# A change to a kernel

A Trainium2 kernel in raw Bass. Each change is traced through the code before it is run; then its result is given, and at the end why.

## The inputs

From the reference program:

~~~python
kernel_name = 'mk_conv_seq_d2_conv_nchw1024_r2_0e93b4'
~~~

The reference program's inputs, by name, type and shape:

~~~text
x: float32 [16, 512, 32, 32]
L0_conv_w1: float32 [32, 64, 144]
L0_conv_b1: float32 [2048]
L0_conv_w2: float32 [32, 16, 64]
L0_conv_b2: float32 [512]
L1_conv_theta_w: float32 [128, 512]
L1_conv_theta_b: float32 [128]
L1_conv_phi_w: float32 [128, 512]
L1_conv_phi_b: float32 [128]
L1_conv_g_w: float32 [128, 512]
L1_conv_g_b: float32 [128]
L1_conv_w_w: float32 [512, 128]
L1_conv_w_b: float32 [512]
L1_conv_bn_gamma: float32 [512]
L1_conv_bn_beta: float32 [512]
L1_conv_bn_mean: float32 [512]
L1_conv_bn_var: float32 [512]
~~~

## The kernel

This version passes the check below.

~~~python
import concourse.bass as bass
from concourse import mybir
from contextlib import ExitStack
F32 = mybir.dt.float32
F32R = mybir.dt.float32r
ALU = mybir.AluOpType
ACT = mybir.ActivationFunctionType
AX = mybir.AxisListType
P = 128
BATCH, CHANNELS, SIDE = 16, 512, 32
PIXELS = SIDE * SIDE
PITCH = SIDE + 2
PADDED = PITCH * PITCH
BLOCKS = CHANNELS // P
HALF = PIXELS // 2
HALF_ROWS = SIDE // 2
HIDDEN, MODEL_CH, WINDOW = 64, 16, 144
MODELS = 32
GROUPS = BLOCKS
PAIRS = 4
SLOTS = 2 * GROUPS
GROUP_CHUNKS = 9
SHIFTS = [(0, 0)] + [(r, c) for r in (-1, 0, 1) for c in (-1, 0, 1) if (r, c) != (0, 0)]
QBLOCKS = PIXELS // P
QUARTER = 2 * P
QUARTERS = PIXELS // QUARTER
ROWS_HELD = 4
ARRIVAL = (1, 3, 0, 2)
BY_VECTOR = 2
BN_EPS = 1e-5
def conv_attention(nc, x, w1_rows, w2_t, proj_t, ww, per_channel, out):
    with ExitStack() as ctx:
        def sb(name, shape, dt=F32):
            return ctx.enter_context(nc.sbuf_tensor(name, shape, dt))
        def sem(name):
            return ctx.enter_context(nc.semaphore(name))
        xp = sb("xp", [P, BLOCKS, PADDED])
        xp_hi = sb("xp_hi", [P, BLOCKS, PADDED], F32R)
        xp_lo = sb("xp_lo", [P, BLOCKS, PADDED], F32R)
        x1 = sb("x1", [P, BLOCKS, PIXELS])
        x1_hi = sb("x1_hi", [P, BLOCKS, PIXELS], F32R)
        x1_lo = sb("x1_lo", [P, BLOCKS, PIXELS], F32R)
        hidden = sb("hidden", [P, PAIRS, HALF])
        w_first = sb("w_first", [P, GROUPS, PAIRS, HIDDEN])
        w_last = sb("w_last", [P, GROUPS, PAIRS, HIDDEN])
        w_mid_hi = sb("w_mid_hi", [P, GROUPS, PAIRS, P], F32R)
        w_mid_lo = sb("w_mid_lo", [P, GROUPS, PAIRS, P], F32R)
        w2s = sb("w2s", [P, GROUPS * PAIRS, 2 * MODEL_CH])
        wp_hi = sb("wp_hi", [P, 3, BLOCKS, P], F32R)
        wp_lo = sb("wp_lo", [P, 3, BLOCKS, P], F32R)
        ww_hi = sb("ww_hi", [P, CHANNELS], F32R)
        ww_lo = sb("ww_lo", [P, CHANNELS], F32R)
        tp_hi = sb("tp_hi", [P, 2, PIXELS], F32R)
        tp_lo = sb("tp_lo", [P, 2, PIXELS], F32R)
        g_hi = sb("g_hi", [P, QBLOCKS, P], F32R)
        g_lo = sb("g_lo", [P, QBLOCKS, P], F32R)
        probs = sb("probs", [P, 2, PIXELS])
        pt_hi = sb("pt_hi", [P, QBLOCKS, QUARTER], F32R)
        pt_lo = sb("pt_lo", [P, QBLOCKS, QUARTER], F32R)
        y_hi = sb("y_hi", [P, QUARTER], F32R)
        y_lo = sb("y_lo", [P, QUARTER], F32R)
        ident = sb("ident", [P, P])
        columns = sb("columns", [P, per_channel.shape[1]])
        b1s, b2s, pbs = columns[:, 0:16], columns[:, 16:20], columns[:, 20:23]
        bn = columns[:, 23:43].rearrange("p (v k) -> p v k", v=5)
        inv = sb("inv", [P, BLOCKS])
        shift = sb("shift", [P, BLOCKS])
        bn_a = sb("bn_a", [P, BLOCKS])
        bn_b = sb("bn_b", [P, BLOCKS])
        neg_max = sb("neg_max", [P, 2])
        row_sum = sb("row_sum", [P, ROWS_HELD])
        row_inv = sb("row_inv", [P, ROWS_HELD])
        hidden_halves = hidden[:, :, :].rearrange("p q n -> p (q n)").rearrange("p (s n) -> p s n", s=2)
        softmax_rows = [probs[:, 0, :], probs[:, 1, :], hidden_halves[:, 0, :], hidden_halves[:, 1, :]]
        g_t = hidden_halves[:, 1, :]
        def stage(n, a):
            whole = isinstance(n, int) and n == 0
            return softmax_rows[a if whole else min(a, 2)]
        mid_raw = x1[:, 0:2, :].rearrange("p k n -> p (k n)").rearrange("p (g q m) -> p g q m", g=GROUPS, q=PAIRS)
        wp_raw = x1[:, 2:4, :].rearrange("p k n -> p (k n)")[:, 0:3 * BLOCKS * P].rearrange(
            "p (w k o) -> p w k o", w=3, k=BLOCKS)
        ww_raw = x1[:, 3, PIXELS - BLOCKS * P:PIXELS].rearrange("p (k o) -> p k o", k=BLOCKS)
        ps = ctx.enter_context(nc.psum_tensor("ps", [P, 8, HALF], F32))
        BANK_T, BANK_Y, BANK_DX = 4, 6, 7
        def y_bank(j):
            return BANK_Y + j % 2
        def z_bank(j, v):
            return y_bank(j + 1 - v)
        score_banks = [ps[:, 0:2, :], ps[:, 2:4, :]]
        def padded(t, k):
            return t[:, k, :].rearrange("p (h w) -> p h w", w=PITCH)
        padded_all = xp[:, :, :].rearrange("p k (h w) -> p k h w", w=PITCH)
        def shifted(t, chunk, half):
            dr, dc = SHIFTS[chunk // BLOCKS]
            r0 = 1 + dr + HALF_ROWS * half
            return padded(t, chunk % BLOCKS)[:, r0:r0 + HALF_ROWS, 1 + dc:1 + dc + SIDE]
        def inside(t, k):
            return padded(t, k)[:, 1:1 + SIDE, 1:1 + SIDE]
        w_mid_loaded = sem("w_mid_loaded")
        w_l0_loaded = sem("w_l0_loaded")
        w_l1_loaded = sem("w_l1_loaded")
        borders_zero = sem("borders_zero")
        w_mid_zero = sem("w_mid_zero")
        weights_zero = sem("weights_zero")
        ident_zero = sem("ident_zero")
        ident_ready = sem("ident_ready")
        w_mid_rounded = sem("w_mid_rounded")
        w_mid_split = sem("w_mid_split")
        wp_rounded = sem("wp_rounded")
        wp_split = sem("wp_split")
        bn_step = sem("bn_step")
        var_ready = sem("var_ready")
        std_ready = sem("std_ready")
        ww_scaled = sem("ww_scaled")
        ww_transposed = sem("ww_transposed")
        ww_rounded = sem("ww_rounded")
        ww_split = sem("ww_split")
        x_loaded = [sem(f"x_loaded_{a}") for a in range(BLOCKS)]
        xp_copied = sem("xp_copied")
        xp_rounded = sem("xp_rounded")
        xp_split_odd = sem("xp_split_odd")
        xp_split_even = sem("xp_split_even")
        hidden_summed = sem("hidden_summed")
        hidden_ready = sem("hidden_ready")
        dx_summed = sem("dx_summed")
        x1_ready = sem("x1_ready")
        x1_rounded = sem("x1_rounded")
        x1_split = sem("x1_split")
        projected = sem("projected")
        proj_biased = sem("proj_biased")
        tp_split = sem("tp_split")
        scored = sem("scored")
        max_found = sem("max_found")
        exp_done = sem("exp_done")
        inv_done = sem("inv_done")
        normalized = sem("normalized")
        transposed = sem("transposed")
        t_rounded = sem("t_rounded")
        t_split = sem("t_split")
        y_summed = sem("y_summed")
        y_rounded = sem("y_rounded")
        y_split = sem("y_split")
        z_summed = sem("z_summed")
        out_added = sem("out_added")
        stored = [sem("stored_0"), sem("stored_1")]
        TH, PH, G = 0, 1, 2
        PROJECTIONS = [(0, TH, 4), (0, PH, 5), (1, PH, 4), (0, G, 5), (1, G, 4), (1, TH, 6)]
        TP_ORDER = [p[:2] for p in PROJECTIONS if p[1] != G]
        def proj_step(half, w):
            return [p[:2] for p in PROJECTIONS].index((half, w))
        T_PER = 2 * (QBLOCKS + 1)
        block = ctx.enter_context(nc.Block())
        @block.sync
        def _(sp):
            def load_x(n, a):
                k = ARRIVAL[a]
                sp.dma_start(stage(n, a), x[n, k * P:(k + 1) * P, :]).then_inc(x_loaded[a], 16)
            def load_first_blocks(n):
                sp.wait_ge(transposed, (n - 1) * T_PER)
                load_x(n, 0)
                load_x(n, 1)
            def store_quarter(n, j):
                sp.wait_ge(out_added, n * 8 + 2 * j + 2)
                sp.dma_start(out[n, :, j * QUARTER:(j + 1) * QUARTER].rearrange("(k p) n -> p k n", p=P),
                             x1[:, :, j * QUARTER:(j + 1) * QUARTER]).then_inc(stored[j // 2], 16)
            def batch(n, has_next, has_second):
                if has_next:
                    sp.wait_ge(dx_summed, n * SLOTS + SLOTS)
                    load_x(n + 1, 2)
                    sp.wait_ge(xp_copied, (n + 1) * BLOCKS + 3)
                    load_x(n + 1, 3)
                for j in range(QUARTERS):
                    store_quarter(n, j)
                if has_second:
                    load_first_blocks(n + 2)
            load_x(0, 0)
            load_x(0, 1)
            rows = w1_rows.rearrange("(g r) d -> r g d", g=GROUPS)
            sp.wait_ge(w_mid_zero, 1)
            for q in range(PAIRS):
                at, cut = 2 * P * q, 32 * q + 16
                sp.dma_start(mid_raw[0:cut, :, q, 0:HIDDEN], rows[at + P:at + P + cut]).then_inc(w_mid_loaded, 16)
                sp.dma_start(mid_raw[cut:P, :, q, HIDDEN:P], rows[at + P + cut:at + 2 * P]).then_inc(w_mid_loaded, 16)
            load_x(0, 2)
            load_x(0, 3)
            sp.wait_ge(weights_zero, 1)
            for q in range(PAIRS):
                at = 2 * P * q
                sp.dma_start(w_first[32 * q:P, :, q, :], rows[at + 32 * q:at + P]).then_inc(w_l0_loaded, 16)
                sp.dma_start(w_last[0:32 * q + 32, :, q, :],
                             rows[at + 2 * P:at + 2 * P + 32 * q + 32]).then_inc(w_l0_loaded, 16)
            for half in range(2):
                sp.dma_start(w2s[half * HIDDEN:(half + 1) * HIDDEN, :, half * MODEL_CH:(half + 1) * MODEL_CH],
                             w2_t[half].rearrange("m d c -> d m c")).then_inc(w_l0_loaded, 16)
            sp.dma_start(columns[:, :], per_channel).then_inc(w_l0_loaded, 16)
            for w in range(3):
                sp.dma_start(wp_raw[:, w, :, :], proj_t[w].rearrange("(k p) o -> p k o", p=P)).then_inc(w_l1_loaded, 16)
            sp.dma_start(ww_raw, ww.rearrange("(k p) o -> p k o", p=P)).then_inc(w_l1_loaded, 16)
            sp.wait_ge(xp_copied, 2)
            load_x(1, 0)
            load_x(1, 1)
            with sp.Fori(0, BATCH - 2) as n:
                batch(n, True, True)
            batch(BATCH - 2, True, False)
            batch(BATCH - 1, False, False)
            for s in stored:
                sp.wait_ge(s, 16 * 2 * BATCH)
        W_MID_DMAS, W_L0_DMAS, W_L1_DMAS = 2 * PAIRS, 2 * PAIRS + 3, 4
        @block.tensor
        def _(pe):
            mm = nc.tensor.matmul
            def hidden_mid(n, s, q):
                half, grp = divmod(s, GROUPS)
                chunk = GROUP_CHUNKS * grp + 2 * q + 1
                if s > 0:
                    pe.wait_ge(hidden_ready, (n * SLOTS + s - 1) * PAIRS + q + 1)
                elif q < 2:
                    pe.wait_ge(xp_split_odd, n * BY_VECTOR + q + 1)
                if s == 1 and q == 0:
                    pe.wait_ge(xp_split_even, (n + 1) * (BLOCKS - BY_VECTOR))
                mid_hi, mid_lo = w_mid_hi[:, grp, q, :], w_mid_lo[:, grp, q, :]
                for i, (w, image) in enumerate(((mid_hi, xp_hi), (mid_hi, xp_lo), (mid_lo, xp_hi))):
                    mm(ps[:, q, :], w, shifted(image, chunk, half), start=(i == 0), stop=False, skip_group_check=True)
            def hidden_ends(n, s, q):
                half, grp = divmod(s, GROUPS)
                chunk = GROUP_CHUNKS * grp + 2 * q
                if s == 0 and q == 0:
                    pe.wait_ge(xp_copied, (n + 1) * BLOCKS)
                mm(ps[0:HIDDEN, q, :], w_first[:, grp, q, :], shifted(xp, chunk, half), start=False, stop=True,
                   skip_group_check=True)
                mm(ps[HIDDEN:P, q, :], w_last[:, grp, q, :], shifted(xp, chunk + 2, half), start=False, stop=True,
                   skip_group_check=True).then_inc(hidden_summed, 1)
            def dx(n, s):
                pe.wait_ge(hidden_ready, n * SLOTS * PAIRS + (s + 1) * PAIRS)
                if s > 0:
                    pe.wait_ge(x1_ready, n * SLOTS + s)
                elif not (isinstance(n, int) and n == 0):
                    pe.wait_ge(out_added, n * 8)
                for q in range(PAIRS):
                    last = mm(ps[32 * q:32 * q + 32, BANK_DX, :], w2s[:, (s % GROUPS) * PAIRS + q, :],
                              hidden[:, q, :], start=True, stop=True)
                last.then_inc(dx_summed, 1)
            def project(n, half, w):
                step = proj_step(half, w)
                bank = ps[:, PROJECTIONS[step][2], :]
                if step in (0, 2):
                    pe.wait_ge(x1_split, n * SLOTS + GROUPS * (half + 1))
                if 2 <= step < 5:
                    pe.wait_ge(tp_split, n * 4 + step - 1)
                cols = slice(half * HALF, (half + 1) * HALF)
                for k in range(BLOCKS):
                    mm(bank, wp_hi[:, w, k, :], x1_hi[:, k, cols], start=(k == 0), stop=False)
                    mm(bank, wp_hi[:, w, k, :], x1_lo[:, k, cols], start=False, stop=False)
                    last = mm(bank, wp_lo[:, w, k, :], x1_hi[:, k, cols], start=False, stop=(k == BLOCKS - 1))
                last.then_inc(projected, 1)
            def scores(n, i):
                if i == 0:
                    pe.wait_ge(tp_split, n * 4 + 3)
                if i == QBLOCKS // 2:
                    pe.wait_ge(tp_split, n * 4 + 4)
                if i >= 2:
                    pe.wait_ge(exp_done, n * QBLOCKS + i - 1)
                rows = slice(i * P, (i + 1) * P)
                for half in range(2):
                    bank, cols = ps[:, 2 * (i % 2) + half, :], slice(half * HALF, (half + 1) * HALF)
                    mm(bank, tp_hi[:, TH, rows], tp_hi[:, PH, cols], start=True, stop=False)
                    mm(bank, tp_hi[:, TH, rows], tp_lo[:, PH, cols], start=False, stop=False)
                    last = mm(bank, tp_lo[:, TH, rows], tp_hi[:, PH, cols], start=False, stop=True)
                last.then_inc(scored, 1)
            def transpose(n, tau):
                for u in range(2):
                    if tau == 0:
                        src = g_t
                        if u == 0:
                            pe.wait_ge(proj_biased, n * 6 + 5)
                    else:
                        if u == 0:
                            pe.wait_ge(normalized, n * QBLOCKS + tau)
                        pe.wait_ge(t_split, n * T_PER + 2 * (tau - 1) + u + 1)
                        src = softmax_rows[(tau - 1) % ROWS_HELD]
                    for v in range(4):
                        c = (4 * u + v) * P
                        last = nc.tensor.transpose(ps[:, BANK_T + u, v * P:(v + 1) * P], src[:, c:c + P], ident[:, :])
                    last.then_inc(transposed, 1)
            def attend(n, j):
                if j > 0:
                    pe.wait_ge(out_added, n * 8 + 2 * j - 1)
                bank = ps[:, y_bank(j), 0:QUARTER]
                for m in range(QBLOCKS):
                    if m % 4 == 0:
                        pe.wait_ge(t_split, n * T_PER + 2 * (2 * j + 2) + m // 4 + 1)
                    mm(bank, g_hi[:, m, :], pt_hi[:, m, :], start=(m == 0), stop=False)
                    mm(bank, g_hi[:, m, :], pt_lo[:, m, :], start=False, stop=False)
                    last = mm(bank, g_lo[:, m, :], pt_hi[:, m, :], start=False, stop=(m == QBLOCKS - 1))
                last.then_inc(y_summed, 1)
            def output(n, j, v):
                if v == 0:
                    pe.wait_ge(y_rounded, n * QUARTERS + j + 1)
                    if j > 0:
                        pe.wait_ge(out_added, n * 8 + 2 * j)
                places = [ps[:, z_bank(j, v), e * QUARTER:(e + 1) * QUARTER] for e in range(2)]
                for e in range(2):
                    c = slice((2 * v + e) * P, (2 * v + e + 1) * P)
                    mm(places[e], ww_hi[:, c], y_hi[:, :], start=(e == 0), stop=False, skip_group_check=True)
                    mm(places[e], ww_lo[:, c], y_hi[:, :], start=False, stop=False, skip_group_check=True)
                if v == 0:
                    pe.wait_ge(y_split, n * QUARTERS + j + 1)
                for e in range(2):
                    c = slice((2 * v + e) * P, (2 * v + e + 1) * P)
                    last = mm(places[e], ww_hi[:, c], y_lo[:, :], start=False, stop=True, skip_group_check=True)
                last.then_inc(z_summed, 1)
            def image_slot(n, s):
                for q in range(PAIRS):
                    hidden_mid(n, s, q)
                hidden_ends(n, s, 0)
                dx(n, s - 1)
                for q in range(1, PAIRS):
                    hidden_ends(n, s, q)
            def batch(n, has_next):
                project(n, 0, TH)
                dx(n, SLOTS - 1)
                project(n, 0, PH)
                project(n, 1, PH)
                project(n, 0, G)
                scores(n, 0)
                project(n, 1, G)
                scores(n, 1)
                transpose(n, 0)
                for i in range(QBLOCKS):
                    j = i // 2
                    if i % 2 == 0:
                        if i + 2 < QBLOCKS:
                            scores(n, i + 2)
                        elif has_next:
                            hidden_mid(n + 1, 0, 0)
                            hidden_mid(n + 1, 0, 1)
                        if j > 0:
                            attend(n, j - 1)
                        transpose(n, i + 1)
                        if i == 0:
                            project(n, 1, TH)
                    else:
                        if j > 0:
                            output(n, j - 1, 0)
                        if i + 2 < QBLOCKS:
                            scores(n, i + 2)
                        elif has_next:
                            hidden_mid(n + 1, 0, 2)
                            hidden_mid(n + 1, 0, 3)
                        transpose(n, i + 1)
                        if j > 0:
                            output(n, j - 1, 1)
                if has_next:
                    hidden_ends(n + 1, 0, 0)
                    hidden_ends(n + 1, 0, 1)
                attend(n, QUARTERS - 1)
                if has_next:
                    hidden_ends(n + 1, 0, 2)
                    hidden_ends(n + 1, 0, 3)
                output(n, QUARTERS - 1, 0)
                output(n, QUARTERS - 1, 1)
                if has_next:
                    for s in range(1, SLOTS):
                        image_slot(n + 1, s)
            pe.wait_ge(w_mid_split, 1)
            for q in range(PAIRS):
                hidden_mid(0, 0, q)
            pe.wait_ge(w_l0_loaded, 16 * W_L0_DMAS)
            for q in range(PAIRS):
                hidden_ends(0, 0, q)
            for s in range(1, GROUPS):
                pe.wait_ge(w_mid_split, s + 1)
                image_slot(0, s)
            pe.wait_ge(ident_ready, 1)
            pe.wait_ge(ww_scaled, BLOCKS)
            for k in range(BLOCKS):
                last = nc.tensor.transpose(ps[:, BANK_Y, k * P:(k + 1) * P], ww_raw[:, k, :], ident[:, :])
            last.then_inc(ww_transposed, 1)
            for s in range(GROUPS, SLOTS):
                image_slot(0, s)
            pe.wait_ge(wp_split, 1)
            pe.wait_ge(ww_split, 1)
            with pe.Fori(0, BATCH - 1) as n:
                batch(n, True)
            batch(BATCH - 1, False)
        @block.scalar
        def _(act):
            activation = nc.scalar.activation
            def relu(n, s, q):
                act.wait_ge(hidden_summed, n * SLOTS * PAIRS + s * PAIRS + q + 1)
                if q == 0 and s > 0:
                    act.wait_ge(dx_summed, n * SLOTS + s)
                grp = s % GROUPS
                activation(hidden[:, q, :], ps[:, q, :], ACT.Relu,
                           bias=b1s[:, grp * PAIRS + q:grp * PAIRS + q + 1]).then_inc(hidden_ready, 1)
            def round_x1(n, s):
                half, grp = divmod(s, GROUPS)
                act.wait_ge(x1_ready, n * SLOTS + s + 1)
                cols = slice(half * HALF, (half + 1) * HALF)
                nc.scalar.copy(x1_hi[:, grp, cols], x1[:, grp, cols]).then_inc(x1_rounded, 1)
            def bias_projection(n, half, w):
                step = proj_step(half, w)
                act.wait_ge(projected, n * 6 + step + 1)
                cols = slice(half * HALF, (half + 1) * HALF)
                if w == G:
                    act.wait_ge(dx_summed, n * SLOTS + SLOTS)
                dst = g_t[:, cols] if w == G else tp_hi[:, w, cols]
                activation(dst, ps[:, PROJECTIONS[step][2], :], ACT.Identity,
                           bias=pbs[:, w:w + 1]).then_inc(proj_biased, 1)
            def exp_rows(n, i):
                act.wait_ge(max_found, n * QBLOCKS + i + 1)
                if i < 3:
                    act.wait_ge(xp_copied, last_x_copied(n, i))
                else:
                    act.wait_ge(transposed, n * T_PER + 2 * (i - ROWS_HELD) + 4)
                e = slice(i % ROWS_HELD, i % ROWS_HELD + 1)
                activation(softmax_rows[i % ROWS_HELD], score_banks[i % 2], ACT.Exp,
                           bias=neg_max[:, i % 2:i % 2 + 1], accum_out=row_sum[:, e]).then_inc(exp_done, 1)
            def last_x_copied(n, i):
                if isinstance(n, int) and n == BATCH - 1:
                    return BATCH * BLOCKS
                return (n + 1) * BLOCKS + (i + 1 if i < 2 else BLOCKS)
            def round_transposed(n, tau):
                for u in range(2):
                    act.wait_ge(transposed, n * T_PER + 2 * tau + u + 1)
                    src = ps[:, BANK_T + u, :].rearrange("p (m n) -> p m n", m=4)
                    if tau == 0:
                        dst = g_hi[:, 4 * u:4 * u + 4, :]
                    else:
                        if u == 0 and tau >= 3 and tau % 2 == 1:
                            act.wait_ge(y_summed, n * QUARTERS + (tau - 1) // 2)
                        c = (tau - 1) % 2 * P
                        dst = pt_hi[:, 4 * u:4 * u + 4, c:c + P]
                    nc.scalar.copy(dst, src).then_inc(t_rounded, 1)
            def round_y(n, j):
                act.wait_ge(y_summed, n * QUARTERS + j + 1)
                if j > 0:
                    act.wait_ge(z_summed, n * 8 + 2 * j)
                nc.scalar.copy(y_hi[:, :], ps[:, y_bank(j), 0:QUARTER]).then_inc(y_rounded, 1)
            def round_image(n, a):
                act.wait_ge(xp_copied, n * BLOCKS + a + 1)
                nc.scalar.copy(xp_hi[:, ARRIVAL[a], :], xp[:, ARRIVAL[a], :]).then_inc(xp_rounded, 1)
            def image_slot(n, s):
                relu(n, s, 0)
                round_x1(n, s - 1)
                for q in range(1, PAIRS):
                    relu(n, s, q)
            def batch(n, has_next):
                bias_projection(n, 0, TH)
                round_x1(n, SLOTS - 1)
                bias_projection(n, 0, PH)
                if has_next:
                    round_image(n + 1, 0)
                bias_projection(n, 1, PH)
                if has_next:
                    round_image(n + 1, 1)
                bias_projection(n, 0, G)
                if has_next:
                    round_image(n + 1, 2)
                bias_projection(n, 1, G)
                exp_rows(n, 0)
                round_transposed(n, 0)
                exp_rows(n, 1)
                exp_rows(n, 2)
                for i in range(QBLOCKS):
                    j = i // 2
                    if i % 2 == 0 and j > 0:
                        if i + 2 < QBLOCKS:
                            exp_rows(n, i + 2)
                        round_y(n, j - 1)
                        round_transposed(n, i + 1)
                    else:
                        round_transposed(n, i + 1)
                        if i == 0:
                            bias_projection(n, 1, TH)
                        if 2 < i + 2 < QBLOCKS:
                            exp_rows(n, i + 2)
                    if i == 6 and has_next:
                        round_image(n + 1, 3)
                if has_next:
                    relu(n + 1, 0, 0)
                    relu(n + 1, 0, 1)
                round_y(n, QUARTERS - 1)
                if has_next:
                    relu(n + 1, 0, 2)
                    relu(n + 1, 0, 3)
                    for s in range(1, SLOTS):
                        image_slot(n + 1, s)
            round_image(0, 0)
            act.wait_ge(w_mid_loaded, 16 * W_MID_DMAS)
            for grp in range(GROUPS):
                nc.scalar.copy(w_mid_hi[:, grp, :, :], mid_raw[:, grp, :, :]).then_inc(w_mid_rounded, 1)
                if grp < BLOCKS - 1:
                    round_image(0, grp + 1)
            act.wait_ge(w_l0_loaded, 16 * W_L0_DMAS)
            for q in range(PAIRS):
                relu(0, 0, q)
            act.wait_ge(w_l1_loaded, 16 * W_L1_DMAS)
            nc.scalar.copy(wp_hi[:, :, :, :], wp_raw).then_inc(wp_rounded, 1)
            act.wait_ge(var_ready, 1)
            nc.scalar.sqrt(bn_b[:, :], bn_a[:, :]).then_inc(std_ready, 1)
            nc.scalar.preload_act_table(ACT.Exp)
            for s in range(1, GROUPS):
                image_slot(0, s)
            act.wait_ge(ww_transposed, 1)
            nc.scalar.copy(ww_hi[:, :], ps[:, BANK_Y, :]).then_inc(ww_rounded, 1)
            for s in range(GROUPS, SLOTS):
                image_slot(0, s)
            with act.Fori(0, BATCH - 1) as n:
                batch(n, True)
            batch(BATCH - 1, False)
        @block.vector
        def _(dve):
            stt = nc.vector.scalar_tensor_tensor
            def sum_x1(n, s):
                half, grp = divmod(s, GROUPS)
                dve.wait_ge(dx_summed, n * SLOTS + s + 1)
                image = inside(xp, grp)[:, half * HALF_ROWS:(half + 1) * HALF_ROWS, :]
                stt(out=x1[:, grp, half * HALF:(half + 1) * HALF].rearrange("p (h w) -> p h w", w=SIDE),
                    in0=ps[:, BANK_DX, :].rearrange("p (h w) -> p h w", w=SIDE), scalar=b2s[:, grp:grp + 1],
                    in1=image, op0=ALU.add, op1=ALU.add).then_inc(x1_ready, 1)
            def split_x1(n, s):
                half, grp = divmod(s, GROUPS)
                cols = slice(half * HALF, (half + 1) * HALF)
                dve.wait_ge(x1_rounded, n * SLOTS + s + 1)
                nc.vector.tensor_tensor(x1_lo[:, grp, cols], x1[:, grp, cols], x1_hi[:, grp, cols].bitcast(F32),
                                        ALU.subtract).then_inc(x1_split, 1)
            def split_projection(n, half, w):
                step = proj_step(half, w)
                dve.wait_ge(proj_biased, n * 6 + step + 1)
                cols = slice(half * HALF, (half + 1) * HALF)
                stt(out=tp_lo[:, w, cols], in0=ps[:, PROJECTIONS[step][2], :], scalar=pbs[:, w:w + 1],
                    in1=tp_hi[:, w, cols].bitcast(F32), op0=ALU.add, op1=ALU.subtract).then_inc(tp_split, 1)
            def copy_image(n, a):
                dve.wait_ge(x_loaded[a], (n + 1) * 16)
                nc.vector.tensor_copy(inside(xp, ARRIVAL[a]), stage(n, a).rearrange("p (h w) -> p h w", w=SIDE)
                                      ).then_inc(xp_copied, 1)
            def split_image(n, a):
                k = ARRIVAL[a]
                dve.wait_ge(xp_rounded, n * BLOCKS + a + 1)
                nc.vector.tensor_tensor(xp_lo[:, k, :], xp[:, k, :], xp_hi[:, k, :].bitcast(F32),
                                        ALU.subtract).then_inc(xp_split_odd, 1)
            def find_max(n, i):
                dve.wait_ge(scored, n * QBLOCKS + i + 1)
                nc.vector.tensor_reduce(neg_max[:, i % 2:i % 2 + 1], score_banks[i % 2], op=ALU.max, axis=AX.XY,
                                        negate=True).then_inc(max_found, 1)
            def invert_sum(n, i):
                e = slice(i % ROWS_HELD, i % ROWS_HELD + 1)
                dve.wait_ge(exp_done, n * QBLOCKS + i + 1)
                nc.vector.reciprocal(row_inv[:, e], row_sum[:, e]).then_inc(inv_done, 1)
            def split_transposed(n, tau):
                for u in range(2):
                    dve.wait_ge(t_rounded, n * T_PER + 2 * tau + u + 1)
                    src = ps[:, BANK_T + u, :].rearrange("p (m n) -> p m n", m=4)
                    if tau == 0:
                        hi, lo = (t[:, 4 * u:4 * u + 4, :] for t in (g_hi, g_lo))
                    else:
                        c = (tau - 1) % 2 * P
                        hi, lo = (t[:, 4 * u:4 * u + 4, c:c + P] for t in (pt_hi, pt_lo))
                    nc.vector.tensor_tensor(lo, src, hi.bitcast(F32), ALU.subtract).then_inc(t_split, 1)
            def split_y(n, j):
                dve.wait_ge(y_rounded, n * QUARTERS + j + 1)
                nc.vector.tensor_tensor(y_lo[:, :], ps[:, y_bank(j), 0:QUARTER], y_hi[:, :].bitcast(F32),
                                        ALU.subtract).then_inc(y_split, 1)
            def add_out(n, j, v):
                dve.wait_ge(z_summed, n * 8 + 2 * j + v + 1)
                for e in range(2):
                    k = 2 * v + e
                    place = x1[:, k, j * QUARTER:(j + 1) * QUARTER]
                    last = stt(out=place, in0=ps[:, z_bank(j, v), e * QUARTER:(e + 1) * QUARTER],
                               scalar=shift[:, k:k + 1], in1=place, op0=ALU.add, op1=ALU.add)
                last.then_inc(out_added, 1)
            def batch(n, has_next):
                split_projection(n, 0, TH)
                sum_x1(n, SLOTS - 1)
                split_x1(n, SLOTS - 1)
                if has_next:
                    dve.wait_ge(hidden_summed, (n + 1) * SLOTS * PAIRS)
                    copy_image(n + 1, 0)
                split_projection(n, 0, PH)
                if has_next:
                    copy_image(n + 1, 1)
                    split_image(n + 1, 0)
                    copy_image(n + 1, 2)
                split_projection(n, 1, PH)
                if has_next:
                    split_image(n + 1, 1)
                    copy_image(n + 1, 3)
                find_max(n, 0)
                invert_sum(n, 0)
                find_max(n, 1)
                split_transposed(n, 0)
                find_max(n, 2)
                invert_sum(n, 1)
                split_transposed(n, 1)
                split_projection(n, 1, TH)
                for i in range(1, QBLOCKS):
                    j = i // 2
                    if i + 1 < QBLOCKS:
                        invert_sum(n, i + 1)
                    if i % 2 == 1 and j > 0:
                        add_out(n, j - 1, 0)
                    if i + 2 < QBLOCKS:
                        find_max(n, i + 2)
                    if i % 2 == 0 and j > 0:
                        split_y(n, j - 1)
                    split_transposed(n, i + 1)
                    if i % 2 == 1 and j > 0:
                        add_out(n, j - 1, 1)
                split_y(n, QUARTERS - 1)
                add_out(n, QUARTERS - 1, 0)
                add_out(n, QUARTERS - 1, 1)
                if has_next:
                    dve.wait_ge(stored[0], (n + 1) * 32)
                    for s in range(GROUPS):
                        sum_x1(n + 1, s)
                        split_x1(n + 1, s)
                    dve.wait_ge(stored[1], (n + 1) * 32)
                    for s in range(GROUPS, SLOTS - 1):
                        sum_x1(n + 1, s)
                        split_x1(n + 1, s)
            nc.vector.memset(mid_raw, 0.0).then_inc(w_mid_zero, 1)
            dve.wait_ge(borders_zero, 1)
            copy_image(0, 0)
            copy_image(0, 1)
            split_image(0, 0)
            def split_w_mid(grp):
                dve.wait_ge(w_mid_rounded, grp + 1)
                nc.vector.tensor_tensor(w_mid_lo[:, grp, :, :], mid_raw[:, grp, :, :],
                                        w_mid_hi[:, grp, :, :].bitcast(F32), ALU.subtract).then_inc(w_mid_split, 1)
            split_w_mid(0)
            split_image(0, 1)
            copy_image(0, 2)
            copy_image(0, 3)
            for grp in range(1, GROUPS):
                split_w_mid(grp)
            dve.wait_ge(wp_rounded, 1)
            nc.vector.tensor_tensor(wp_lo[:, :, :, :], wp_raw, wp_hi[:, :, :, :].bitcast(F32),
                                    ALU.subtract).then_inc(wp_split, 1)
            steps = [0]
            def chain(instruction):
                steps[0] += 1
                instruction.then_inc(bn_step, 1)
                dve.wait_ge(bn_step, steps[0])
            WB, GAMMA, BETA, MEAN, VAR = range(5)
            tt, ts = nc.vector.tensor_tensor, nc.vector.tensor_scalar
            dve.wait_ge(w_l0_loaded, 16 * W_L0_DMAS)
            dve.wait_ge(w_l1_loaded, 16 * W_L1_DMAS)
            ts(bn_a[:, :], bn[:, VAR, :], BN_EPS, None, ALU.add).then_inc(var_ready, 1)
            dve.wait_ge(std_ready, 1)
            chain(nc.vector.reciprocal(inv[:, :], bn_b[:, :]))
            chain(tt(bn_b[:, :], inv[:, :], inv[:, :], ALU.mult))
            chain(tt(bn_b[:, :], bn_b[:, :], bn_a[:, :], ALU.mult))
            chain(ts(bn_b[:, :], bn_b[:, :], -0.5, 1.5, ALU.mult, ALU.add))
            chain(tt(inv[:, :], inv[:, :], bn_b[:, :], ALU.mult))
            chain(tt(inv[:, :], inv[:, :], bn[:, GAMMA, :], ALU.mult))
            chain(tt(shift[:, :], bn[:, WB, :], bn[:, MEAN, :], ALU.subtract))
            chain(tt(shift[:, :], shift[:, :], inv[:, :], ALU.mult))
            chain(tt(shift[:, :], shift[:, :], bn[:, BETA, :], ALU.add))
            for k in range(BLOCKS):
                ts(ww_raw[:, k, :], ww_raw[:, k, :], inv[:, k:k + 1], None, ALU.mult).then_inc(ww_scaled, 1)
            for s in range(GROUPS - 1):
                sum_x1(0, s)
                split_x1(0, s)
            dve.wait_ge(ww_rounded, 1)
            tt(ww_lo[:, :], ps[:, BANK_Y, :], ww_hi[:, :].bitcast(F32), ALU.subtract).then_inc(ww_split, 1)
            for s in range(GROUPS - 1, SLOTS - 1):
                sum_x1(0, s)
                split_x1(0, s)
            with dve.Fori(0, BATCH - 1) as n:
                batch(n, True)
            batch(BATCH - 1, False)
        @block.gpsimd
        def _(pool):
            def normalize(n, i):
                pool.wait_ge(inv_done, n * QBLOCKS + i + 1)
                rows, e = softmax_rows[i % ROWS_HELD], slice(i % ROWS_HELD, i % ROWS_HELD + 1)
                nc.gpsimd.tensor_tensor(rows, rows, row_inv[:, e].to_broadcast([P, PIXELS]),
                                        ALU.mult).then_inc(normalized, 1)
            def split_image(n, a):
                k = ARRIVAL[a]
                pool.wait_ge(xp_rounded, n * BLOCKS + a + 1)
                nc.gpsimd.tensor_tensor(xp_lo[:, k, :], xp[:, k, :], xp_hi[:, k, :].bitcast(F32),
                                        ALU.subtract).then_inc(xp_split_even, 1)
            def batch(n, has_next):
                if has_next:
                    split_image(n + 1, 2)
                normalize(n, 0)
                for i in range(1, QBLOCKS):
                    normalize(n, i)
                if has_next:
                    split_image(n + 1, 3)
            for edge in (padded_all[:, :, 0:PITCH:PITCH - 1, :], padded_all[:, :, 1:1 + SIDE, 0:PITCH:PITCH - 1]):
                last = nc.gpsimd.memset(edge, 0.0)
            last.then_inc(borders_zero, 1)
            nc.gpsimd.memset(w_first[:, :, :, :], 0.0)
            nc.gpsimd.memset(w_last[:, :, :, :], 0.0)
            nc.gpsimd.memset(w2s[:, :, :], 0.0).then_inc(weights_zero, 1)
            nc.gpsimd.memset(ident[:, :], 0.0).then_inc(ident_zero, 1)
            pool.wait_ge(ident_zero, 1)
            nc.gpsimd.affine_select(out=ident[:, :], in_=ident[:, :], compare_op=ALU.not_equal, fill=1.0, base=0,
                                    pattern=[[-1, P]], channel_multiplier=1).then_inc(ident_ready, 1)
            split_image(0, 2)
            split_image(0, 3)
            with pool.Fori(0, BATCH - 1) as n:
                batch(n, True)
            batch(BATCH - 1, False)
def kernel(x, L0_conv_w1, L0_conv_b1, L0_conv_w2, L0_conv_b2, L1_conv_theta_w, L1_conv_theta_b, L1_conv_phi_w,
           L1_conv_phi_b, L1_conv_g_w, L1_conv_g_b, L1_conv_w_w, L1_conv_w_b, L1_conv_bn_gamma, L1_conv_bn_beta,
           L1_conv_bn_mean, L1_conv_bn_var):
    import numpy as np
    import concourse.bacc as bacc
    from concourse.bass_utils import run_bass_kernel_spmd
    x = np.asarray(x)
    arrays = {
        "x": x.reshape(BATCH, CHANNELS, PIXELS),
        "w1_rows": np.asarray(L0_conv_w1).transpose(0, 2, 1).reshape(MODELS * WINDOW, HIDDEN),
        "w2_t": np.asarray(L0_conv_w2).transpose(0, 2, 1).reshape(MODELS // 2, 2, HIDDEN, MODEL_CH).transpose(1, 0, 2, 3),
        "proj_t": np.stack([np.asarray(w).T for w in (L1_conv_theta_w, L1_conv_phi_w, L1_conv_g_w)]),
        "ww": np.asarray(L1_conv_w_w),
        "per_channel": np.concatenate([np.asarray(v).reshape(-1, P) for v in (
            L0_conv_b1, L0_conv_b2, L1_conv_theta_b, L1_conv_phi_b, L1_conv_g_b, L1_conv_w_b, L1_conv_bn_gamma,
            L1_conv_bn_beta, L1_conv_bn_mean, L1_conv_bn_var)]).T,
    }
    arrays = {name: np.ascontiguousarray(a) for name, a in arrays.items()}
    nc = bacc.Bacc("TRN2", target_bir_lowering=False, num_devices=1)
    aps = {name: nc.dram_tensor(f"in_{name}", a.shape, mybir.dt.from_np(a.dtype), kind="ExternalInput").ap()
           for name, a in arrays.items()}
    out = nc.dram_tensor("out", (BATCH, CHANNELS, PIXELS), F32, kind="ExternalOutput").ap()
    conv_attention(nc, out=out, **aps)
    r = run_bass_kernel_spmd(nc, [{f"in_{name}": a for name, a in arrays.items()}], core_ids=[0])
    return r.results[0]["out"].reshape(x.shape)
~~~

## The check

Each version is built for the chip and then run in the instruction-level simulator with its race detector on. The run must end, and the outputs must be finite and agree with the reference within bounds. A version can fail by a data race, a semaphore race, a deadlock, NaN or inf, wrong values, a read of memory that it has not written, or a refusal by the build. The simulator fills memory that was never written with NaN and refuses most reads of bytes that still belong to an earlier tile. The race detector takes semaphore waits and drains, with what follows from them, as order. Queue order serves between TensorE's matmuls and transposes, except in the row-tile case below; on another engine it does not order a compute instruction's write after an earlier compute instruction's read, whatever the distance. It also counts as data races, when nothing orders them, two engines on one PSUM bank and 32-partition quadrant, reads included; two matmuls from different row tiles of one tiling mode into one bank and quadrant; and two Pool instructions in which different Q7 cores both read or both write the same 16 partitions, the cores being counted from each operand's start partition. A wait on an engine's compute instruction covers its earlier compute instructions. Most reads of SBUF or PSUM bytes last written under another tensor's name are refused, padding included.

## Change 1, to the kernel above

~~~diff
--- before.py
+++ after.py
@@ -27,7 +27,11 @@
 ROWS_HELD = 4
 ARRIVAL = (1, 3, 0, 2)
 BY_VECTOR = 2
+BAND = 32
+STACK_ROWS = 3 * BAND
 BN_EPS = 1e-5
+def pair_order(s):
+    return (0, 1, 2, 3) if s == 0 else (0, 3, 1, 2)
 def conv_attention(nc, x, w1_rows, w2_t, proj_t, ww, per_channel, out):
     with ExitStack() as ctx:
         def sb(name, shape, dt=F32):
@@ -50,13 +54,9 @@
         wp_lo = sb("wp_lo", [P, 3, BLOCKS, P], F32R)
         ww_hi = sb("ww_hi", [P, CHANNELS], F32R)
         ww_lo = sb("ww_lo", [P, CHANNELS], F32R)
-        tp_hi = sb("tp_hi", [P, 2, PIXELS], F32R)
-        tp_lo = sb("tp_lo", [P, 2, PIXELS], F32R)
-        g_hi = sb("g_hi", [P, QBLOCKS, P], F32R)
-        g_lo = sb("g_lo", [P, QBLOCKS, P], F32R)
+        w_stack = sb("w_stack", [STACK_ROWS, GROUPS, 3, HIDDEN], F32R)
+        arena = sb("arena", [P, 10 * PIXELS], F32R)
         probs = sb("probs", [P, 2, PIXELS])
-        pt_hi = sb("pt_hi", [P, QBLOCKS, QUARTER], F32R)
-        pt_lo = sb("pt_lo", [P, QBLOCKS, QUARTER], F32R)
         y_hi = sb("y_hi", [P, QUARTER], F32R)
         y_lo = sb("y_lo", [P, QUARTER], F32R)
         ident = sb("ident", [P, P])
@@ -70,6 +70,20 @@
         neg_max = sb("neg_max", [P, 2])
         row_sum = sb("row_sum", [P, ROWS_HELD])
         row_inv = sb("row_inv", [P, ROWS_HELD])
+        held = sb("held", [P, GROUPS + 2])
+        def in_arena(at, blocks, cols):
+            return arena[:, at * PIXELS:at * PIXELS + blocks * cols].rearrange("p (b c) -> p b c", b=blocks)
+        tp_hi, tp_lo = in_arena(0, 2, PIXELS), in_arena(2, 2, PIXELS)
+        pt_hi, pt_lo = in_arena(4, QBLOCKS, QUARTER), in_arena(6, QBLOCKS, QUARTER)
+        g_hi, g_lo = in_arena(8, QBLOCKS, P), in_arena(9, QBLOCKS, P)
+        LOW, HIGH = 0, 1
+        def stack_of(grp, band):
+            at = (2 * ((grp - 1) % GROUPS) + band) * PADDED
+            return arena[0:STACK_ROWS, at:at + PADDED]
+        def stack_block(grp):
+            return (GROUP_CHUNKS * grp + 2) % BLOCKS
+        assert 2 * PADDED <= 4 * PIXELS
+        assert 2 * GROUPS * PADDED <= 10 * PIXELS
         hidden_halves = hidden[:, :, :].rearrange("p q n -> p (q n)").rearrange("p (s n) -> p s n", s=2)
         softmax_rows = [probs[:, 0, :], probs[:, 1, :], hidden_halves[:, 0, :], hidden_halves[:, 1, :]]
         g_t = hidden_halves[:, 1, :]
@@ -77,6 +91,8 @@
             whole = isinstance(n, int) and n == 0
             return softmax_rows[a if whole else min(a, 2)]
         mid_raw = x1[:, 0:2, :].rearrange("p k n -> p (k n)").rearrange("p (g q m) -> p g q m", g=GROUPS, q=PAIRS)
+        w_stack_raw = x1[0:STACK_ROWS, 0, 0:3 * GROUPS * HIDDEN].rearrange(
+            "p (g v d) -> p g v d", g=GROUPS, v=3)
         wp_raw = x1[:, 2:4, :].rearrange("p k n -> p (k n)")[:, 0:3 * BLOCKS * P].rearrange(
             "p (w k o) -> p w k o", w=3, k=BLOCKS)
         ww_raw = x1[:, 3, PIXELS - BLOCKS * P:PIXELS].rearrange("p (k o) -> p k o", k=BLOCKS)
@@ -90,14 +106,17 @@
         def padded(t, k):
             return t[:, k, :].rearrange("p (h w) -> p h w", w=PITCH)
         padded_all = xp[:, :, :].rearrange("p k (h w) -> p k h w", w=PITCH)
-        def shifted(t, chunk, half):
+        def shifted_in(image, chunk, half):
             dr, dc = SHIFTS[chunk // BLOCKS]
             r0 = 1 + dr + HALF_ROWS * half
-            return padded(t, chunk % BLOCKS)[:, r0:r0 + HALF_ROWS, 1 + dc:1 + dc + SIDE]
+            return image.rearrange("p (h w) -> p h w", w=PITCH)[:, r0:r0 + HALF_ROWS, 1 + dc:1 + dc + SIDE]
+        def shifted(t, chunk, half):
+            return shifted_in(t[:, chunk % BLOCKS, :], chunk, half)
         def inside(t, k):
             return padded(t, k)[:, 1:1 + SIDE, 1:1 + SIDE]
         w_mid_loaded = sem("w_mid_loaded")
         w_l0_loaded = sem("w_l0_loaded")
+        w_stack_loaded = sem("w_stack_loaded")
         w_l1_loaded = sem("w_l1_loaded")
         borders_zero = sem("borders_zero")
         w_mid_zero = sem("w_mid_zero")
@@ -106,6 +125,9 @@
         ident_ready = sem("ident_ready")
         w_mid_rounded = sem("w_mid_rounded")
         w_mid_split = sem("w_mid_split")
+        w_stack_zero = sem("w_stack_zero")
+        w_stack_rounded = sem("w_stack_rounded")
+        w_stack_split = sem("w_stack_split")
         wp_rounded = sem("wp_rounded")
         wp_split = sem("wp_split")
         bn_step = sem("bn_step")
@@ -120,6 +142,7 @@
         xp_rounded = sem("xp_rounded")
         xp_split_odd = sem("xp_split_odd")
         xp_split_even = sem("xp_split_even")
+        stacked = [sem(f"stacked_{g}") for g in range(GROUPS)]
         hidden_summed = sem("hidden_summed")
         hidden_ready = sem("hidden_ready")
         dx_summed = sem("dx_summed")
@@ -196,6 +219,11 @@
             for w in range(3):
                 sp.dma_start(wp_raw[:, w, :, :], proj_t[w].rearrange("(k p) o -> p k o", p=P)).then_inc(w_l1_loaded, 16)
             sp.dma_start(ww_raw, ww.rearrange("(k p) o -> p k o", p=P)).then_inc(w_l1_loaded, 16)
+            sp.wait_ge(w_stack_zero, 1)
+            for part in range(3):
+                place = w_stack_raw[part * BAND:(part + 1) * BAND]
+                sp.dma_start(place[:, :, 2, :], rows[2 * P:2 * P + BAND]).then_inc(w_stack_loaded, 16)
+                sp.dma_start(place[:, :, 0, :], rows[7 * P - BAND:7 * P]).then_inc(w_stack_loaded, 16)
             sp.wait_ge(xp_copied, 2)
             load_x(1, 0)
             load_x(1, 1)
@@ -213,10 +241,10 @@
                 half, grp = divmod(s, GROUPS)
                 chunk = GROUP_CHUNKS * grp + 2 * q + 1
                 if s > 0:
-                    pe.wait_ge(hidden_ready, (n * SLOTS + s - 1) * PAIRS + q + 1)
+                    pe.wait_ge(hidden_ready, (n * SLOTS + s - 1) * PAIRS + pair_order(s - 1).index(q) + 1)
                 elif q < 2:
                     pe.wait_ge(xp_split_odd, n * BY_VECTOR + q + 1)
-                if s == 1 and q == 0:
+                if s == 1 and q == pair_order(0)[0]:
                     pe.wait_ge(xp_split_even, (n + 1) * (BLOCKS - BY_VECTOR))
                 mid_hi, mid_lo = w_mid_hi[:, grp, q, :], w_mid_lo[:, grp, q, :]
                 for i, (w, image) in enumerate(((mid_hi, xp_hi), (mid_hi, xp_lo), (mid_lo, xp_hi))):
@@ -230,6 +258,21 @@
                    skip_group_check=True)
                 mm(ps[HIDDEN:P, q, :], w_last[:, grp, q, :], shifted(xp, chunk + 2, half), start=False, stop=True,
                    skip_group_check=True).then_inc(hidden_summed, 1)
+            def hidden_stacked(n, s):
+                half, grp = divmod(s, GROUPS)
+                if s <= GROUPS:
+                    pe.wait_ge(stacked[grp], (n + 1) * 6 * 16)
+                w = w_stack[:, grp, :, :].rearrange("p v d -> p (v d)")
+                for q, band, chunk, w_cols in ((0, LOW, 2, w[:, HIDDEN:3 * HIDDEN]), (3, HIGH, 6, w[:, 0:2 * HIDDEN])):
+                    mm(ps[:, q, :], w_cols, shifted_in(stack_of(grp, band), GROUP_CHUNKS * grp + chunk, half),
+                       start=False, stop=False, skip_group_check=True)
+            def hidden_outer(n, s):
+                half, grp = divmod(s, GROUPS)
+                chunk = GROUP_CHUNKS * grp
+                mm(ps[0:HIDDEN, 0, :], w_first[:, grp, 0, :], shifted(xp, chunk, half), start=False, stop=True,
+                   skip_group_check=True).then_inc(hidden_summed, 1)
+                mm(ps[HIDDEN:P, 3, :], w_last[:, grp, 3, :], shifted(xp, chunk + GROUP_CHUNKS - 1, half),
+                   start=False, stop=True, skip_group_check=True).then_inc(hidden_summed, 1)
             def dx(n, s):
                 pe.wait_ge(hidden_ready, n * SLOTS * PAIRS + (s + 1) * PAIRS)
                 if s > 0:
@@ -310,12 +353,13 @@
                     last = mm(places[e], ww_hi[:, c], y_lo[:, :], start=False, stop=True, skip_group_check=True)
                 last.then_inc(z_summed, 1)
             def image_slot(n, s):
-                for q in range(PAIRS):
+                for q in pair_order(s - 1):
                     hidden_mid(n, s, q)
-                hidden_ends(n, s, 0)
+                hidden_stacked(n, s)
+                hidden_outer(n, s)
                 dx(n, s - 1)
-                for q in range(1, PAIRS):
-                    hidden_ends(n, s, q)
+                hidden_ends(n, s, 1)
+                hidden_ends(n, s, 2)
             def batch(n, has_next):
                 project(n, 0, TH)
                 dx(n, SLOTS - 1)
@@ -368,6 +412,7 @@
             pe.wait_ge(w_l0_loaded, 16 * W_L0_DMAS)
             for q in range(PAIRS):
                 hidden_ends(0, 0, q)
+            pe.wait_ge(w_stack_split, 1)
             for s in range(1, GROUPS):
                 pe.wait_ge(w_mid_split, s + 1)
                 image_slot(0, s)
@@ -387,7 +432,7 @@
         def _(act):
             activation = nc.scalar.activation
             def relu(n, s, q):
-                act.wait_ge(hidden_summed, n * SLOTS * PAIRS + s * PAIRS + q + 1)
+                act.wait_ge(hidden_summed, (n * SLOTS + s) * PAIRS + pair_order(s).index(q) + 1)
                 if q == 0 and s > 0:
                     act.wait_ge(dx_summed, n * SLOTS + s)
                 grp = s % GROUPS
@@ -441,10 +486,12 @@
                 act.wait_ge(xp_copied, n * BLOCKS + a + 1)
                 nc.scalar.copy(xp_hi[:, ARRIVAL[a], :], xp[:, ARRIVAL[a], :]).then_inc(xp_rounded, 1)
             def image_slot(n, s):
-                relu(n, s, 0)
+                order = pair_order(s)
+                relu(n, s, order[0])
+                relu(n, s, order[1])
                 round_x1(n, s - 1)
-                for q in range(1, PAIRS):
-                    relu(n, s, q)
+                relu(n, s, order[2])
+                relu(n, s, order[3])
             def batch(n, has_next):
                 bias_projection(n, 0, TH)
                 round_x1(n, SLOTS - 1)
@@ -495,6 +542,8 @@
             act.wait_ge(w_l0_loaded, 16 * W_L0_DMAS)
             for q in range(PAIRS):
                 relu(0, 0, q)
+            act.wait_ge(w_stack_loaded, 6 * 16)
+            nc.scalar.copy(w_stack[:, :, :, :], w_stack_raw).then_inc(w_stack_rounded, 1)
             act.wait_ge(w_l1_loaded, 16 * W_L1_DMAS)
             nc.scalar.copy(wp_hi[:, :, :, :], wp_raw).then_inc(wp_rounded, 1)
             act.wait_ge(var_ready, 1)
@@ -632,8 +681,15 @@
             split_image(0, 1)
             copy_image(0, 2)
             copy_image(0, 3)
-            for grp in range(1, GROUPS):
+            split_w_mid(1)
+            dve.wait_ge(w_mid_split, 2)
+            nc.vector.memset(w_stack_raw, 0.0).then_inc(w_stack_zero, 1)
+            for grp in range(2, GROUPS):
                 split_w_mid(grp)
+            dve.wait_ge(w_stack_rounded, 1)
+            middle = slice(BAND, 2 * BAND)
+            nc.vector.tensor_tensor(w_stack[middle], w_stack_raw[middle], w_stack[middle].bitcast(F32),
+                                    ALU.subtract).then_inc(w_stack_split, 1)
             dve.wait_ge(wp_rounded, 1)
             nc.vector.tensor_tensor(wp_lo[:, :, :, :], wp_raw, wp_hi[:, :, :, :].bitcast(F32),
                                     ALU.subtract).then_inc(wp_split, 1)
@@ -682,6 +738,20 @@
                 pool.wait_ge(xp_rounded, n * BLOCKS + a + 1)
                 nc.gpsimd.tensor_tensor(xp_lo[:, k, :], xp[:, k, :], xp_hi[:, k, :].bitcast(F32),
                                         ALU.subtract).then_inc(xp_split_even, 1)
+            def hold(c):
+                nc.gpsimd.tensor_tensor(held[:, c:c + 1], ident[:, 0:1], ident[:, 0:1], ALU.mult)
+            def stack(n, grp):
+                k = stack_block(grp)
+                a = ARRIVAL.index(k)
+                if a < BY_VECTOR:
+                    pool.wait_ge(xp_split_odd, n * BY_VECTOR + a + 1)
+                else:
+                    pool.wait_ge(xp_split_even, n * (BLOCKS - BY_VECTOR) + a - BY_VECTOR + 1)
+                hold(grp)
+                for band, rows in enumerate((slice(0, BAND), slice(P - BAND, P))):
+                    for part, image in enumerate((xp_hi, xp_hi, xp_lo)):
+                        pool.dma_start(stack_of(grp, band)[part * BAND:(part + 1) * BAND, :],
+                                       image[rows, k, :]).then_inc(stacked[grp], 16)
             def batch(n, has_next):
                 if has_next:
                     split_image(n + 1, 2)
@@ -689,7 +759,14 @@
                 for i in range(1, QBLOCKS):
                     normalize(n, i)
                 if has_next:
+                    pool.wait_ge(scored, (n + 1) * QBLOCKS)
+                    hold(GROUPS)
+                    stack(n + 1, 1)
                     split_image(n + 1, 3)
+                    pool.wait_ge(y_summed, (n + 1) * QUARTERS)
+                    hold(GROUPS + 1)
+                    for grp in (2, 3, 0):
+                        stack(n + 1, grp)
             for edge in (padded_all[:, :, 0:PITCH:PITCH - 1, :], padded_all[:, :, 1:1 + SIDE, 0:PITCH:PITCH - 1]):
                 last = nc.gpsimd.memset(edge, 0.0)
             last.then_inc(borders_zero, 1)
@@ -702,6 +779,9 @@
                                     pattern=[[-1, P]], channel_multiplier=1).then_inc(ident_ready, 1)
             split_image(0, 2)
             split_image(0, 3)
+            pool.wait_ge(ident_ready, 1)
+            for grp in (1, 2, 3, 0):
+                stack(0, grp)
             with pool.Fori(0, BATCH - 1) as n:
                 batch(n, True)
             batch(BATCH - 1, False)
~~~

### Trace

1. The hunks, in order.
- `BAND=32`, `STACK_ROWS=96`; `pair_order` is (0,1,2,3) for s=0, else (0,3,1,2).
- `tp_*`, `g_*`, `pt_*` become views of `arena` [128,10240]; new `w_stack` [96,4,3,64], `held`, `stack_of`, `stack_block`.
- `w_stack_raw` is `x1[0:96,0,0:768]`, inside `mid_raw`.
- `shifted_in` is split out of `shifted`.
- New semaphores: four `w_stack_*`, `stacked[0..3]`.
- SP: six DMAs into `w_stack_raw`.
- PE: new `hidden_ready` index; `hidden_stacked` and `hidden_outer` on banks 0 and 3; new `image_slot` order; wait on `w_stack_split`.
- ACT: `relu` index and order; copy into `w_stack`.
- DVE: memset of `w_stack_raw`; subtraction on partitions 32:64.
- Pool: `hold`, `stack`, waits on `scored`, `y_summed`, `ident_ready`.

2. SBUF bytes per partition: xp family 55488, x1 family 49152, hidden 8192, w_first+w_last 8192, w_mid 16384, w2s 2048, wp 12288, ww 4096, arena 40960, probs 8192, y 2048, ident 512, columns 172, small tensors 104, w_stack 3072, held 24. The total is 210924. The Trainium skill, "SBUF — State Buffer", gives about 208 KiB usable, 212992 bytes. That leaves 2068 bytes for alignment of 27 tensors.

3. Does the memset of `w_stack_raw` destroy live weights? `mid_raw` group 0 is columns 0:512 of `x1[:,0]`, group 1 is 512:1024, so 0:768 touches both. `dve.wait_ge(w_mid_split, 2)` covers DVE's two reads. The wait `w_mid_rounded>=2` inside `split_w_mid(1)` covers ACT's copies and, through them, the loads. Groups 2 and 3 lie in `x1[:,1]`, untouched.

4. The staging chain: memset, `w_stack_zero`, six DMAs (v=2 and v=0, three bands each), `w_stack_loaded>=96`, ACT copy of all three v, `w_stack_rounded`, DVE subtraction, `w_stack_split`, PE. v=1 keeps the memset's zeros, written under the name `x1`. Can `sum_x1(0,0)` overwrite `x1[:,0,0:512]` under DVE's own earlier read? It waits `dx_summed>=1`, posted in `image_slot(0,1)`, which stands behind `pe.wait_ge(w_stack_split, 1)`. Both inputs of the subtraction start at partition 32, the same quadrant.

5. Start-up cycle? `w_stack_zero` needs `copy_image(0,3)` and `split_w_mid(1)`, whose loads SP issues before its new wait. ACT's `relu(0,0,q)` needs only slot 0 on PE, which precedes the `w_stack_split` wait. DVE's `split_w_mid(2)` and `(3)` need ACT copies that come before ACT's new wait. Every wait has its producer upstream.

6. Values. Each group has 1152 rows, 144 per model. The removed `w_last` term of q=0 used `rows[256:288]` on partitions 0:32, chunk 2, output 64:128. The new one loads `rows[2*P:2*P+BAND]` into v=2; `w[:,64:192]` is [zeros, v2], so output 64:128 receives it, with band LOW = image rows 0:32. The removed `w_first` term of q=3 used `rows[864:896]` on partitions 96:128, chunk 6, output 0:64. `rows[7*P-BAND:7*P]` is 864:896; `w[:,0:128]` is [v0, zeros]; HIGH = rows 96:128. Chunks 9g+2 and 9g+6 share a block: 2, 3, 0, 1 for g=0..3, equal to `stack_block`. Weight bands are (hi, lo, hi) and image bands (hi, hi, lo): the same three products as `hidden_mid`. `hidden_outer` keeps chunks 9g and 9g+8.

7. Counts on `hidden_summed` for s>0: `hidden_outer` posts q=0 then q=3, then `hidden_ends` q=1, q=2. That is four per slot in `pair_order(s)`. For n=0, s=1 `relu` waits 5, 6, 7, 8 for q=0,3,1,2; for n=15, s=7 it waits 509..512 = 16·32. `hidden_ready` is posted in the same order, and `hidden_mid(n,s,q)` indexes with `pair_order(s-1)`: s=1 waits 1..4 for q=0..3, s=2 waits 5,6,7,8 for q=0,3,1,2. Each bank is restarted only after its own `relu`.

8. Bank sharing. The writes to bank 0 (mid, stacked, outer first) all precede increment 1, and those to bank 3 precede increment 2. While ACT reads 0 and 3, PE writes 7, 1, 2. `relu` q=0 is still first and still waits `dx_summed>=n*8+s`, so `hidden[:,3]` is not overwritten under `dx(n,s-1)`; `dx` waits only on `hidden_ready` of slot s-1. All matmul operands start at partition 0, so no second row tile appears. For s>0, `ps[64:128,0]` and `ps[0:64,3]` now get no `stop=True`. The Trainium skill, "PSUM — Partial Sum Buffer", states that `last_mm` has no observable effect and that the next first matmul clears the bank's bits; mid's `start` covers all 128 partitions. On a 96-row float32r stationary operand the Trainium skill does not say more.

9. Stack sources. grp 1: k=3, a=1, `xp_split_odd>=2n+2`. grp 2: k=0, a=2, `xp_split_even>=2n+1`. grp 3: k=1, a=0, odd `>=2n+1`. grp 0: k=2, a=3, even `>=2n+2`, after `split_image(n+1,3)` on the same queue. Each split waited on `xp_rounded`, so `xp_hi` is covered too; both cover all 1156 columns. The Trainium skill, "DMA: Bandwidth & Descriptors", says a float32r destination always casts and that casting is GpSimd-only; these DMAs are issued by `pool`. Can image n+1 overwrite `xp_hi` under a stack DMA of image n? `copy_image(n+1,0)` waits `hidden_summed>=(n+1)*32`, behind PE's four `stacked` waits at s=1..4 (grp 1,2,3,0); rounding and splitting follow the copies.

10. Arena reuse, in elements. grp 1 takes 0:2312, that is `tp_hi` (0:2048) and the start of `tp_lo`. PE's reads end at `scored>=8(n+1)`; DVE's last access, `split_projection(n,1,TH)`, is covered since `scores(n,4)` waits `tp_split>=4n+4`. grp 2 takes 2312:4624, grp 3 4624:6936, grp 0 6936:9248, reaching `pt_hi`, `pt_lo`, `g_hi` and `g_lo`. `y_summed>=4(n+1)` comes from `attend(n,3)`, which waited `t_split>=18n+18`, the last DVE access. In the other direction, the first arena write of batch n is `bias_projection(n,0,TH)` behind `projected>=6n+1`, a PE instruction issued after `image_slot(n,7)`; matmuls finish in program order. DVE's arena writes follow `proj_biased` or `t_rounded`. Every part of a view is rewritten before it is read, all under the name `arena`.

11. `stacked[g]` gains 96 per image, and PE waits for the full 96, 192, ... 1536. Can increments of image n+1 fill the count for image n? They are issued behind `scored>=8(n+1)`, which PE posts after passing the wait for image n. No.

12. `hold` reads `ident[:,0:1]` after `pool.wait_ge(ident_ready, 1)`, from partition 0, so each core keeps its own 16 partitions. Column c is rewritten once per trip; between two writes lie `normalize(n,0)`, PE's wait on `normalized` in `transpose(n,1)`, the later `scores(n,7)` and Pool's wait on `scored`. That chain orders them.

13. Loop cycle? Pool's `scored` wait follows `normalize(n,7)`, which already depends on score 7. `attend(n,3)` needs nothing from Pool after `normalized`, and PE's first waits on `xp_split_even` and `stacked` come later, in `image_slot(n+1,1)`. The last batch stacks nothing and PE runs no slot.

14. No step reached a fault. The riskiest new access is the stack DMA into `arena` over live attention buffers, closed by `pool.wait_ge(scored, (n + 1) * QBLOCKS)` and `pool.wait_ge(y_summed, (n + 1) * QUARTERS)`, and in reverse by `projected`. What remains is the narrow space margin and the 96-row float32r matmul. The version is expected to pass.

Verdict before the run: it passes the check (chance of passing: 77 in 100).

### Result

The version passed the check.

## Why change 1 passed

A near version failed with a data race:

~~~text
RaceCondition: Single-core race (core 0)
WRITE(x1) without proper synchronization with prior op READ(x1) which is DVE instruction #5, but this WRITE is only synchronized with DVE instructions through #3.
Prior Instruction I-2268 : DVE TensorTensor wait:S[w_mid_rounded]>=1 out=[dt.float32r@w_mid_lo_set:[[2048, 128], [1, 512]]] in=[dt.float32@x1_set:[[4096, 128], [1, 512]], dt.float32@w_mid_hi_set:[[2048, 128], [1, 512]]] op=AluOpType.subtract  update:S[w_mid_split]++1
Current Instruction I-2277 : DVE Memset out=[dt.float32@x1_set:[[4096, 96], [1, 768]]] mode=Const constant=0  update:S[w_stack_zero]++1
~~~

From that version to this one (the hunks that bear on the fault; 5 others are left out):

~~~diff
--- before.py
+++ after.py
@@ -686,4 +683,5 @@
             copy_image(0, 3)
             split_w_mid(1)
+            dve.wait_ge(w_mid_split, 2)
             nc.vector.memset(w_stack_raw, 0.0).then_inc(w_stack_zero, 1)
             for grp in range(2, GROUPS):
~~~

The near version broke at the new staging view. `w_stack_raw` is `x1[0:STACK_ROWS, 0, 0:3 * GROUPS * HIDDEN]`, columns 0:768 on 96 partitions. It lies over `mid_raw` group 0 (0:512) and half of group 1 (512:768). DVE reads those bytes in `split_w_mid(0)` and `split_w_mid(1)`, then writes them in `nc.vector.memset(w_stack_raw, 0.0)`.

The deciding rule comes from the check and the message. Outside TensorE, queue order does not order a compute instruction's write after an earlier compute instruction's read; a semaphore wait does. `dve.wait_ge(w_mid_split, 2)` is that wait. Each subtraction posts one increment, so 2 covers both reads.

The near version lacked this line. I-2268 waits `w_mid_rounded>=1` and reads 512 columns of `x1`, so it is `split_w_mid(0)`, DVE instruction #5. I-2277 is the 96 by 768 memset, and it had no wait. Its order reached only #3, likely `copy_image(0, 1)`, through `xp_copied` and `xp_rounded`. A wait for 1 would still leave group 1's read open (not run).

The Trainium skill, "VectorE: DVE Perf Modes", measures a same-engine read after a write. It does not measure this write after a read, so harm on a chip is not shown.

The trace in hindsight. Step 3 decided it: it found the overlap with `mid_raw` groups 0 and 1 and named `dve.wait_ge(w_mid_split, 2)`. Step 14 ranked the `arena` DMAs as riskiest, but the near version broke at the memset.

Step 2, "27 tensors", is false: there are 31. The total of 210924 bytes stands. Step 8, "`dx` waits only on `hidden_ready`", is false: it also waits on `x1_ready`, or on `out_added` for slot 0 when n>0. Step 8 is also wrong that PE writes bank 7 while ACT reads banks 0 and 3: `relu` q=0 waits `dx_summed>=n*8+s`, so `dx(n, s - 1)` has finished with bank 7 before those reads, and the next `dx` waits for all four `relu`. None of these errors changes a conclusion.

Step 2's 212992-byte limit was the skill's approximate figure; the builder's limit is not printed. The result settles the space margin and the 96-row float32r matmul for the build and the simulator only.

To carry over. When a new staging view is laid over bytes of an existing tensor, list the earlier readers of the overlapped columns, including those on the writing engine itself. Check that semaphore waits, or an explicit drain for the writing engine's own reads, cover all of them before the first write, directly or through what other engines waited for.
